# A change to a kernel

A Trainium2 kernel in raw Bass. Each change is traced through the code before it is run; then its result is given, and at the end why.

## The inputs

The reference program's inputs, by name, type and shape:

~~~text
L0_attn_x: float32 [4, 512, 256]
L0_attn_Wq: float32 [256, 2048]
L0_attn_Wkv: float32 [256, 1024]
L0_attn_Wo: float32 [2048, 256]
L0_ffn_SU_ug: float32 [256]
L0_ffn_SU_dp: float32 [1024]
L0_ffn_Wscale_ug: float32 [2048]
L0_ffn_Wscale_dp: float32 [256]
L0_ffn_W_up: float32 [1024, 256]
L0_ffn_W_gate: float32 [1024, 256]
L0_ffn_W_down: float32 [256, 1024]
L1_attn_w_attn: float32 [256, 768]
L1_attn_w_proj: float32 [256, 256]
L1_ffn_w_gate: float32 [256, 8]
L1_ffn_w_gate_up: float32 [8, 256, 256]
L1_ffn_w_down: float32 [8, 128, 256]
L1_ffn_w_sh_gate_up: float32 [256, 1024]
L1_ffn_w_sh_down: float32 [512, 256]
~~~

## The kernel

This version passes the check below. Parts that the changes do not touch are left out, as marked.

~~~python
from contextlib import ExitStack
import numpy as np
import concourse.bass as bass
from concourse import mybir
ALU = mybir.AluOpType
ACT = mybir.ActivationFunctionType
F32 = mybir.dt.float32
BF16 = mybir.dt.bfloat16
F32R = mybir.dt.float32r
U32 = mybir.dt.uint32
AX = mybir.AxisListType.X
P = 128
B, T, D = 4, 512, 256
TT = T // P
# ... lines 15 to 36 left out
class Attention:
    def __init__(self, name, groups, dh, rope, shared_kv):
# ... lines 39 to 48 left out
        self.stacks = 5 if dh == 64 else 2
FIRST = Attention("a0", G0, DH, True, True)
SECOND = Attention("a1", G1, D1, False, False)
def build(nc, x, Wq, Wkv, Wo, SU_ug, SU_dp, Ws_ug, Ws_dp, W_up, W_gate, W_down, w_attn, w_proj,
          w_router, w_gate_up, w_down, w_sh_gate_up, w_sh_down, c_ident, c_had, c_rope, c_mask, c_experts, c_rest, out):
    with ExitStack() as ctx:
# ... lines 55 to 92 left out
                dve.bn_aggr(moments[:, r, :], stats[:, r, :]).then_inc(stats_done, 1)
            dve.wait_ge(stats_done, h * TT + TT)
            dve.tensor_scalar(var[:, 2 * n:2 * n + 2], moments[:, 2 * n:2 * n + 2, 1], EPS, None, ALU.add).then_inc(var_ready, 1)
            dve.wait_ge(rstd_ready, h + 1)
            for r in tiles:
                at = x_all[:, b * TT + r, :]
                dve.tensor_scalar(at, at, moments[:, r, 0:1], rstd[:, r:r + 1], ALU.subtract, ALU.mult).then_inc(normed, 1)
        def root(pool, b, var_ready, rstd_ready):
            for n in range(2):
                pool.wait_ge(var_ready, b * 2 + n + 1)
                pool.tensor_tensor(rstd[:, 2 * n:2 * n + 2], var[:, 2 * n:2 * n + 2], half[:, 0:2], ALU.pow).then_inc(rstd_ready, 1)
        def fetch_x(sp, stage, normed, fetch_more=None):
            sp.wait_ge(x_in, 16)
            with sp.Fori(0, B - 1) as b:
                if fetch_more:
                    fetch_more(sp, b)
                sp.wait_ge(x_turned, (stage * B + b) * KC + KC)
                sp.dma_start(x_cur[:], x_all[:, bass.ts(b + 1, TT), :]).then_inc(x_loaded, 16)
            if fetch_more:
                fetch_more(sp, B - 1)
            sp.wait_ge(x_turned, (stage * B + B) * KC)
            sp.wait_ge(normed, TT)
            sp.dma_start(x_cur[:], x_all[:, 0:TT, :]).then_inc(x_loaded, 16)
            sp.wait_ge(x_loaded, 16 * (B + 1) + stage * B * 16)
        def round_x(act, n, banks):
            for kc in range(KC):
                act.wait_ge(x_turned, n * KC + kc + 1)
                act.copy(x_t[0][:, kc, :], banks[kc][:]).then_inc(x_rounded, 1)
        def rest_x(dve, n, banks):
            for kc in range(KC):
                dve.wait_ge(x_rounded, n * KC + kc + 1)
                dve.tensor_tensor(x_t[1][:, kc, :], banks[kc][:], x_t[0][:, kc, :].bitcast(F32),
                                  ALU.subtract).then_inc(x_t_ready, 1)
        with ExitStack() as st:
            mask32 = sb("mask32", [P, P], F32, st)
            const_in = sem("const_in")
            with nc.Block() as block:
                @block.sync
                def _(sp):
                    sp.dma_start(ident[:], c_ident).then_inc(const_in, 16)
                    sp.dma_start(rest_rows[:], c_rest).then_inc(const_in, 16)
                    sp.dma_start(mask32[:], c_mask).then_inc(const_in, 16)
                    sp.dma_start(x_cur[:], x.rearrange("b (t p) d -> b p t d", p=P)[0]).then_inc(x_loaded, 16)
                @block.vector
                def _(dve):
                    dve.memset(half[:], -0.5)
                    dve.wait_ge(const_in, 16 * 3)
                    dve.tensor_copy(ident16[:], ident[:])
                    dve.tensor_copy(mask16[:], mask32[:])
        def attention(a, stage, load_weights, first_loads, loads, raw, out_weights, scale, fetch_more=None, split_more=None):
            with ExitStack() as st:
                def tmp(name, shape, dt=F32):
                    return sb(f"{a.name}_{name}", shape, dt, st)
                def asem(name):
                    return sem(f"{a.name}_{name}")
                GR, NPV = a.groups, a.pv_groups
                NT = 3 * HEADS
                QK = HEADS + a.kv_heads
                out_tiles = GR * NPV
                width = max(a.cols, NARROW)
                w_qkv = [tmp(f"w_qkv{n}", [P, KC, GR, width], F32R) for n in range(2)]
                w_out = tmp("w_out", [P, out_tiles, D]) if out_weights is None else out_weights
                if a.rope:
                    rope = tmp("rope", [P, 2, TT, DH])
                    q_cos = tmp("q_cos", [P, 2, a.qk_cols])
                    q_sin = tmp("q_sin", [P, 2, a.qk_cols])
                KEYS = a.per_tile if a.shared_kv else HEADS
                qk = tmp("qk", [P, TT, HEADS + KEYS, a.rows])
                v_next = tmp("v_next", [P, TT, a.kv_heads, a.rows])
                v = tmp("v", [P, TT, a.kv_heads, a.rows])
                q_t = tmp("q_t", [P, a.q_stacks, T], F32R)
                k_t = [tmp(f"k_t{n}", [P, T], F32R) for n in range(2)]
                signed = None if a.shared_kv else tmp("signed", [P, T], F32R)
                probs = tmp("probs", [P, 2, PROBS])
                probs_t = tmp("probs_t", [P, HEADS, PROBS])
                nmax = tmp("nmax", [P, 2, TT])
                rowsum = tmp("rowsum", [P, 2, TT])
                rinv = tmp("rinv", [P, 2, TT])
                o_t = tmp("o_t", [P, out_tiles, T])
                if raw is None:
# ... lines 173 to 179 stand in the diff
                    asem(n) for n in ("projected", "qk_read", "v_read", "qk_ready", "v_ready"))
                qk_turned, qk_rounded, qk_t_ready = asem("qk_turned"), asem("qk_rounded"), asem("qk_t_ready")
                scored, maxed, exped, inverted, normalised = (
                    asem(n) for n in ("scored", "maxed", "exped", "inverted", "normalised"))
                turned, probs_t_ready, pv_done, o_ready = (
                    asem(n) for n in ("turned", "probs_t_ready", "pv_done", "o_ready"))
                out_done, sums, stats_done, var_ready, rstd_ready, normed = (
# ... lines 187 to 193 stand in the diff
                C_PV = NPV
# ... lines 195 to 201 stand in the diff
                    with eng.Fori(0, B) as b:
                        group(b, 0, b * GR, True, False)
                        with eng.Fori(1, GR - 1) as g:
                            group(b, g, b * GR + g, False, False)
                        group(b, GR - 1, b * GR + (GR - 1), False, True)
                @block.sync
                def _(sp):
                    if load_weights:
                        load_weights(sp, w_raw, w_out, rope, loaded, others_loaded, out_loaded)
                    if fetch_more:
                        fetch_more(sp, None)
                    fetch_x(sp, stage, normed, fetch_more if split_more else None)
                @block.tensor
                def _(pe):
                    def project(i, t, g):
                        pe.wait_ge(qk_read, i * TT + t + C_PROJ)
                        pe.wait_ge(v_read, i * TT + t + C_PROJ)
                        n, terms = 0, 3 * KC
                        for s, m in PARTS:
                            for kc in range(KC):
                                mm = pe.matmul(misc[:, 0:width], x_t[s][:, kc, t * P:(t + 1) * P], w_qkv[m][:, kc, g, :],
                                               start=(n == 0), stop=(n == terms - 1))
                                n += 1
                        mm.then_inc(projected, 1)
                    def turn_qk(i, after=None):
                        if a.rope:
                            pe.wait_ge(qk_ready, i * TT + TT + C_QK)
                        else:
                            pe.wait_ge(qk_read, i * TT + TT + C_PROJ)
                        for n in range(a.turned):
                            at = 0 if n else HEADS
                            at += (n - 1) * a.per_tile if n else 0
# ... lines 234 to 239 stand in the diff
                                src = qk[:, t, at:at + a.per_tile, :].rearrange("p h r -> p (h r)")
                                mm = pe.transpose(qk_bank[n][:, t * P:(t + 1) * P], src, ident[:])
                            mm.then_inc(qk_turned, 1)
                    def score(i, h):
                        pe.wait_ge(qk_t_ready, i * a.stacks + (2 + h if a.shared_kv else 2))
                        at = 0 if a.q_stacks > 1 else h * a.rows
                        rows = P if a.q_stacks > 1 else a.rows
                        for c, tiles in enumerate(SCORE_BANKS):
                            pe.wait_ge(exped, i * NT + 3 * (h - 1) + c + 1 + C_EXP)
                            for t, col in tiles:
                                n = (t + 1) * P
                                wide = max(n, NARROW)
                                for m in range(2):
                                    pe.matmul(s_bank[c][:, col:col + wide],
                                              q_t[at:at + rows, h if a.q_stacks > 1 else 0, t * P:(t + 1) * P],
                                              k_t[m][at:at + rows, 0:wide], start=(m == 0), stop=False)
                                mm = pe.matmul(s_bank[c][:, col + n - P:col + n], ident16[:], mask16[:],
                                               start=False, stop=True)
                            mm.then_inc(scored, 1)
# ... lines 259 to 265 stand in the diff
                                for t in range(kt, TT):
                                    mm = pe.transpose(t_bank[c][:, col + (t - kt) * P:col + (t - kt + 1) * P],
                                                      probs[:, h % 2, PROB_AT[t] + kt * P:PROB_AT[t] + (kt + 1) * P],
                                                      ident[:])
# ... lines 270 to 276 stand in the diff
                                at = (h % a.per_tile) * a.rows
                                w = (TT - kt) * P
                                mm = pe.matmul(pv_bank[at:at + a.rows, kt * P:T], v[:, kt, h % a.kv_heads, :],
                                               probs_t[:, h, TURN_AT[kt]:TURN_AT[kt] + w],
                                               start=(kt == 0), stop=(kt == TT - 1))
                        mm.then_inc(pv_done, 1)
                    def group(b, g, i, first, last):
                        if first and NPV == 1:
                            pe.wait_ge(sums, b * TT + C_SUM)
# ... lines 286 to 296 stand in the diff
                        if not first:
# ... lines 298 to 303 stand in the diff
                            score(i, 2)
                            turn(i, 1)
                            project(i + 1, 1, ng)
                            project(i + 1, 2, ng)
                            if NPV == 2:
                                turn(i, 2)
                            project(i + 1, 3, ng)
                        elif NPV == 1:
                            score(i, 2)
                            project(i + 1, 1, ng)
                            turn(i, 1)
                            project(i + 1, 2, ng)
                            project(i + 1, 3, ng)
                        else:
                            project(i + 1, 1, ng)
                            score(i, 2)
                            project(i + 1, 2, ng)
                            turn(i, 1)
                            project(i + 1, 3, ng)
                            turn(i, 2)
                        score(i, 3)
                        turn_qk(i + 1, i)
                        if NPV == 1:
                            turn(i, 2)
                        if NPV == 2:
                            if first:
                                pe.wait_ge(sums, b * TT + C_SUM)
                            pv(i, 0)
                        score(i + 1, 0)
                        if last:
                            turn(i, 3, i + 1)
                            score(i + 1, 1)
                            pv(i, NPV - 1)
                            pe.wait_ge(o_ready, i * NPV + NPV + C_O)
# ... lines 338 to 343 stand in the diff
                                        mm = pe.matmul(dst[:, (t % 2) * D:(t % 2) * D + D], o_t[:, k, t * P:(t + 1) * P],
                                                       w_out[:, k, :], start=(k == 0), stop=(k == out_tiles - 1))
                                mm.then_inc(out_done, 1)
                    pe.sem_inc(qk_turned, C_TURNQK)
                    pe.sem_inc(turned, C_TURN)
                    pe.sem_inc(pv_done, C_PV)
                    pe.sem_inc(out_done, C_OUT)
                    pe.sem_inc(out_loaded, 1)
                    if stage == 0:
                        turn_x(pe, 0, t_bank)
                        pe.wait_ge(x_t_ready, KC)
                    pe.wait_ge(w_split, 1)
                    for t in range(TT):
                        project(0, t, 0)
                    turn_qk(0)
                    pe.wait_ge(w_split, GR)
                    score(0, 0)
                    score(0, 1)
                    over_groups(pe, group)
                @block.scalar
# ... lines 364 to 371 stand in the diff
                        act.wait_ge(qk_turned, i * a.turned + n + 1 + C_TURNQK)
                        if n == 0:
                            act.copy(k_t[0][:], qk_bank[0][:]).then_inc(qk_rounded, 1)
                        elif a.shared_kv:
                            for j in range(2):
                                act.copy(q_t[0:64, 2 * (n - 1) + j, :], t_bank[n][64 * j:64 * j + 64, :]).then_inc(qk_rounded, 1)
                        else:
                            act.activation(signed[:], qk_bank[n][:], ACT.Copy, scale=rest_rows[:, 1:2]).then_inc(
                                qk_rounded, 1)
                    def exp(i, h, banks=range(3)):
                        act.wait_ge(turned, i * NT + 3 * (h - 2) + 3 + C_TURN)
                        for c, tiles in [(c, SCORE_BANKS[c]) for c in banks]:
                            act.wait_ge(maxed, i * NT + 3 * h + c + 1)
                            for t, col in tiles:
                                w, s = (t + 1) * P, STAT_AT[t]
                                e = act.activation(probs[:, h % 2, PROB_AT[t]:PROB_AT[t] + w], s_bank[c][:, col:col + w],
                                                   ACT.Exp, bias=nmax[:, h % 2, s:s + 1],
                                                   accum_out=rowsum[:, h % 2, s:s + 1])
                            e.then_inc(exped, 1)
                    def take_turned(i, h):
                        if h % a.per_tile == 0:
                            act.wait_ge(pv_done, (i - 1) * NPV + h // a.per_tile + 1 + C_PV)
                        for c, w in enumerate(TURN_WIDTH):
                            act.wait_ge(turned, i * NT + 3 * h + c + 1 + C_TURN)
                            act.copy(probs_t[:, h, 512 * c:512 * c + w], t_bank[c][:, 0:w]).then_inc(probs_t_ready, 1)
                    def take_pv(b, g, i, n):
                        act.wait_ge(pv_done, i * NPV + n + 1 + C_PV)
                        act.wait_ge(out_done, b * 2 + C_OUT)
                        act.copy(o_t[:, g * NPV + n, :], pv_bank[:]).then_inc(o_ready, 1)
                    def group(b, g, i, first, last):
                        if not first:
                            exp(i, 0)
                            take_turned(i - 1, 3)
                            exp(i, 1)
                            take_pv(b, g - 1, i - 1, NPV - 1)
                        if last:
                            round_x(act, stage * B + b + 1, t_bank)
                        if first:
                            take_turned(i, 0)
                            take_turned(i, 1)
                            read_v(i + 1, 0)
                            exp(i, 2)
                            read_v(i + 1, 1)
                            read_v(i + 1, 2)
                            if NPV == 2:
                                take_turned(i, 2)
                            read_v(i + 1, 3)
                        elif NPV == 1:
                            take_turned(i, 0)
                            read_v(i + 1, 0)
                            exp(i, 2)
                            read_v(i + 1, 1)
                            take_turned(i, 1)
                            read_v(i + 1, 2)
                            read_v(i + 1, 3)
                        else:
                            read_v(i + 1, 0)
                            take_turned(i, 0)
                            read_v(i + 1, 1)
                            exp(i, 2)
                            read_v(i + 1, 2)
                            take_turned(i, 1)
                            read_v(i + 1, 3)
                            take_turned(i, 2)
                        exp(i, 3, [0, 1])
                        round_qk(i + 1, 0)
                        round_qk(i + 1, 1)
                        exp(i, 3, [2])
                        if NPV == 1:
                            take_turned(i, 2)
                        if NPV == 2:
                            take_pv(b, g, i, 0)
                            round_qk(i + 1, 2)
                        if last:
                            exp(i + 1, 0)
                            take_turned(i, 3)
                            exp(i + 1, 1)
                            take_pv(b, g, i, NPV - 1)
                    act.sem_inc(exped, C_EXP)
                    act.sem_inc(v_read, C_PROJ)
                    act.sem_inc(o_ready, C_O)
                    act.sem_inc(probs_t_ready, C_PT)
                    def round_weights(g):
                        act.activation(w_qkv[0][:, :, g, 0:HEADS * a.dh], w_raw[:, :, g, 0:HEADS * a.dh], ACT.Copy, scale=scale)
                        act.copy(w_qkv[0][:, :, g, HEADS * a.dh:], w_raw[:, :, g, HEADS * a.dh:]).then_inc(w_rounded, 1)
                    if stage == 0:
                        round_x(act, 0, t_bank)
                    act.wait_ge(loaded if stage == 0 else early_in, first_loads)
                    round_weights(0)
                    act.wait_ge(padded, 1)
                    for t in range(TT):
                        read_v(0, t)
                    if stage == 0:
                        act.wait_ge(others_loaded, loads)
                    for g in range(1, GR):
                        round_weights(g)
                    for n in range(a.turned):
                        round_qk(0, n)
                    exp(0, 0)
                    exp(0, 1)
                    over_groups(act, group)
                @block.vector
                def _(dve):
                    def take_qk(i, t):
                        dve.wait_ge(projected, i * TT + t + 1)
                        src = misc[:, 0:a.qk_cols].rearrange("p (h d) -> p h d", h=QK)
                        if not a.rope:
                            if t == 0:
                                dve.wait_ge(qk_turned, i * a.turned + C_TURNQK)
                            dve.tensor_copy(qk[:, t, :, 0:a.dh], src)
                            dve.tensor_copy(qk[:, t, :, a.dh:], src).then_inc(qk_read, 1)
                            return
                        dve.wait_ge(qk_ready, i * TT + t - 1 + C_QK)
                        hd = DH // 2
                        cos = rope[:, 0, t:t + 1, :].to_broadcast([P, QK, DH])
                        sin_lo = rope[:, 1, t:t + 1, 0:hd].to_broadcast([P, QK, hd])
                        sin_hi = rope[:, 1, t:t + 1, hd:DH].to_broadcast([P, QK, hd])
                        by_cos = q_cos[:, t % 2, :].rearrange("p (h d) -> p h d", h=QK)
                        by_sin = q_sin[:, t % 2, :].rearrange("p (h d) -> p h d", h=QK)
                        dve.tensor_tensor(by_cos, src, cos, ALU.mult)
                        dve.tensor_tensor(by_sin[:, :, 0:hd], src[:, :, hd:DH], sin_lo, ALU.mult)
                        dve.tensor_tensor(by_sin[:, :, hd:DH], src[:, :, 0:hd], sin_hi, ALU.mult).then_inc(qk_read, 1)
                    def maxima(i, h):
                        for c, tiles in enumerate(SCORE_BANKS):
                            dve.wait_ge(scored, i * NT + 3 * h + c + 1)
                            for t, col in tiles:
                                s = STAT_AT[t]
                                m = dve.tensor_reduce(nmax[:, h % 2, s:s + 1], s_bank[c][:, col:col + (t + 1) * P], AX,
                                                      ALU.max, negate=True)
                            m.then_inc(maxed, 1)
                    def normalise(i, h):
                        dve.wait_ge(exped, i * NT + 3 * h + 3 + C_EXP)
                        dve.reciprocal(rinv[:, h % 2, :], rowsum[:, h % 2, :]).then_inc(inverted, 1)
                        dve.wait_ge(inverted, i * HEADS + h + 1)
                        for t in reversed(range(TT)):
                            s = STAT_AT[t]
                            at = probs[:, h % 2, PROB_AT[t]:PROB_AT[t] + (t + 1) * P]
                            m = dve.tensor_scalar(at, at, rinv[:, h % 2, s:s + 1], None, ALU.mult)
                        m.then_inc(normalised, 1)
                    def rest_qk(i, n):
                        if n == 0:
                            dve.wait_ge(qk_rounded, i * a.stacks + 1)
                            dve.tensor_tensor(k_t[1][:], qk_bank[0][:], k_t[0][:].bitcast(F32),
                                              ALU.subtract).then_inc(qk_t_ready, 1)
                        elif a.shared_kv:
                            for j in range(2):
                                h = 2 * (n - 1) + j
                                dve.wait_ge(qk_rounded, i * a.stacks + 2 * n + 1)
                                dve.tensor_tensor(q_t[64:128, h, :], t_bank[n][64 * j:64 * j + 64, :],
                                                  q_t[0:64, h, :].bitcast(F32), ALU.subtract).then_inc(qk_t_ready, 1)
                        else:
                            dve.wait_ge(qk_rounded, i * a.stacks + 2)
                            dve.scalar_tensor_tensor(q_t[:, 0, :], qk_bank[n][:], rest_rows[:, 0:1], signed[:].bitcast(F32),
                                                     ALU.mult, ALU.add).then_inc(qk_t_ready, 1)
# ... lines 526 to 535 stand in the diff
                            take_qk(i + 1, 0)
                        if not first:
                            normalise(i, 1)
                        if not first and NPV == 2:
                            take_qk(i + 1, 1)
                        maxima(i, 2)
                        if first or NPV == 1:
                            take_qk(i + 1, 1)
                        take_qk(i + 1, 2)
                        if NPV == 1:
                            take_qk(i + 1, 3)
                        normalise(i, 2)
                        if NPV == 2:
                            take_qk(i + 1, 3)
                        maxima(i, 3)
                        rest_qk(i + 1, 0)
                        rest_qk(i + 1, 1)
                        normalise(i, 3)
                        maxima(i + 1, 0)
                        if last:
                            if NPV == 2:
                                rest_qk(i + 1, 2)
                            maxima(i + 1, 1)
                            normalise(i + 1, 0)
                            normalise(i + 1, 1)
                            for n, src in enumerate((misc, pv_bank)):
                                dve.wait_ge(out_done, b * 2 + n + 1 + C_OUT)
                                for t in (2 * n, 2 * n + 1):
                                    dve.tensor_tensor(x_all[:, b * TT + t, :], src[:, (t % 2) * D:(t % 2) * D + D],
                                                      x_all[:, b * TT + t, :], ALU.add).then_inc(sums, 1)
                                norm_rows(dve, b, n, sums, b * TT + 2 * n + 2 + C_SUM, stats_done, var_ready, rstd_ready, normed)
                    dve.sem_inc(qk_read, C_PROJ)
                    dve.sem_inc(sums, C_SUM)
                    if a.rows != a.dh:
                        dve.memset(v_next[:, :, :, a.dh:], 0.0).then_inc(padded, 1)
                    else:
                        dve.sem_inc(padded, 1)
                    def rest_weights(g):
                        q = slice(0, HEADS * a.dh)
                        dve.wait_ge(w_rounded, g + 1)
                        dve.scalar_tensor_tensor(w_qkv[1][:, :, g, q], w_raw[:, :, g, q], scale,
                                                 w_qkv[0][:, :, g, q].bitcast(F32), ALU.mult, ALU.subtract)
                        dve.tensor_tensor(w_qkv[1][:, :, g, HEADS * a.dh:], w_raw[:, :, g, HEADS * a.dh:],
                                          w_qkv[0][:, :, g, HEADS * a.dh:].bitcast(F32), ALU.subtract).then_inc(w_split, 1)
                    if stage == 0:
                        rest_x(dve, 0, t_bank)
                        dve.wait_ge(loaded, first_loads)
                    rest_weights(0)
                    for t in range(TT):
                        take_qk(0, t)
                    for g in range(1, GR):
                        rest_weights(g)
                    for n in range(a.turned):
                        rest_qk(0, n)
                    dve.wait_ge(x_in, 16)
                    maxima(0, 0)
                    maxima(0, 1)
                    normalise(0, 0)
                    normalise(0, 1)
                    over_groups(dve, group)
                @block.gpsimd
                def _(pool):
                    def add_rotated(i, t):
                        pool.wait_ge(qk_read, i * TT + t + 1 + C_PROJ)
                        if t == 0:
                            pool.wait_ge(qk_turned, i * a.turned + C_TURNQK)
                        pool.tensor_tensor(qk[:, t, 0:QK, :].rearrange("p h d -> p (h d)"), q_cos[:, t % 2, :],
                                           q_sin[:, t % 2, :], ALU.add)
                        pool.tensor_tensor(qk[:, t, QK, :], q_cos[:, t % 2, HEADS * DH:], q_sin[:, t % 2, HEADS * DH:],
                                           ALU.add).then_inc(qk_ready, 1)
                    def place_v(i):
# ... lines 607 to 613 stand in the diff
                            for t in range(TT):
                                add_rotated(i + 1, t)
                        if split_more and (first or last):
                            split_more(pool, b, last)
                        if last:
                            root(pool, b, var_ready, rstd_ready)
                    pool.sem_inc(qk_ready, C_QK)
                    if split_more:
                        pool.sem_inc(w2_split, 1)
                    pool.sem_inc(v_ready, C_V)
                    if a.rope:
                        for t in range(TT):
                            add_rotated(0, t)
                    over_groups(pool, group)
        def load_first(sp, w_qkv, w_out, rope, loaded, others_loaded, out_loaded):
            qd = HEADS * DH
            sp.dma_start(rope[:], c_rope.rearrange("s (t p) d -> p s t d", p=P)).then_inc(loaded, 16)
            for groups, done in ((slice(0, 1), loaded), (slice(1, G0), others_loaded)):
                for kc in range(KC):
                    rows = slice(kc * P, (kc + 1) * P)
                    for src, first, n, at in ((Wq, 0, qd, 0), (Wkv, 0, DH, qd), (Wkv, HK * DH, DH, qd + DH)):
                        sp.dma_start(w_qkv[:, kc, groups, at:at + n],
                                     src[rows, first + groups.start * n:first + groups.stop * n].rearrange(
                                         "p (g c) -> p g c", c=n)).then_inc(done, 16)
            sp.dma_start(x_all[:], x.rearrange("b (t p) d -> p (b t) d", p=P)).then_inc(x_in, 16)
            sp.dma_start(w_out[:], Wo.rearrange("(k p) n -> p k n", p=P)).then_inc(out_loaded, 16)
        w_rows = early[:, 0:2 * MT * D].rearrange("p (r k) -> p r k", k=D)
        wd_rows = early[:, 2 * MT * D:].rearrange("p (r k) -> p r k", k=INTER)
        FIRST_ROWS = 3 + 5
        had = sb("had", [P, 2, P])
        ws_ug = sb("ws_ug", [P, 2 * MT])
        ws_dp = sb("ws_dp", [P, KC])
        su_ug = sb("su_ug", [P, KC])
        su_dp = sb("su_dp", [P, MT])
        def fetch_rows(sp, _):
            sp.dma_start(had[:], c_had.rearrange("s p k -> p s k")).then_inc(early_in, 16)
            with nc.allow_non_contiguous_dma(reason="small vectors to columns"):
                sp.dma_start(ws_ug[:], Ws_ug.rearrange("(r p) -> p r", p=P)).then_inc(early_in, 16)
                sp.dma_start(ws_dp[:], Ws_dp.rearrange("(r p) -> p r", p=P)).then_inc(early_in, 16)
                sp.dma_start(su_ug[:], SU_ug.rearrange("(r p) -> p r", p=P)).then_inc(early_in, 16)
                sp.dma_start(su_dp[:], SU_dp.rearrange("(r p) -> p r", p=P)).then_inc(early_in, 16)
            sp.dma_start(w_rows[:, 0:MT, :], W_up.rearrange("(r p) k -> p r k", p=P)).then_inc(early_in, 16)
            sp.dma_start(w_rows[:, MT:2 * MT, :], W_gate.rearrange("(r p) k -> p r k", p=P)).then_inc(early_in, 16)
            sp.dma_start(wd_rows, W_down.rearrange("(r p) k -> p r k", p=P)).then_inc(early_in, 16)
        def prepare_first(f_up, f_gate, f_down):
            with ExitStack() as st:
                def tmp(name, shape, dt=F32):
                    return sb(name, shape, dt, st)
                w_t = tmp("w_t", [P, KC, 2 * INTER])
                wd_t = tmp("wd_t", [P, MT, D])
                wd_t2 = tmp("wd_t2", [P, MT, D])
                prep_scaled, prep_turned, prep_out = (sem(f"prep_{s}") for s in ("scaled", "turned", "out"))
                prep_had, prep_mixed, prep_dve, prep_rounded = (sem(f"prep_{s}") for s in ("had", "mixed", "dve", "rounded"))
                with nc.Block() as block:
                    @block.vector
                    def _(dve):
                        dve.wait_ge(early_in, 16 * FIRST_ROWS)
                        for r in range(2 * MT):
                            dve.tensor_scalar(w_rows[:, r, :], w_rows[:, r, :], ws_ug[:, r:r + 1], None,
                                              ALU.mult).then_inc(prep_scaled, 1)
                        for r in range(KC):
                            dve.tensor_scalar(wd_rows[:, r, :], wd_rows[:, r, :], ws_dp[:, r:r + 1], None,
                                              ALU.mult).then_inc(prep_scaled, 1)
                        dve.tensor_scalar(su_ug[:], su_ug[:], D ** -0.5, None, ALU.mult).then_inc(prep_dve, 1)
                        dve.tensor_scalar(su_dp[:], su_dp[:], 0.5 * INTER ** -0.5, None, ALU.mult).then_inc(prep_dve, 1)
                        dve.wait_ge(prep_out, 12)
                        src, dst, n = wd_t, wd_t2, 0
                        h = 1
                        while h < MT:
                            a = src[:].rearrange("p (j s h) d -> p j s (h d)", s=2, h=h)
                            o = dst[:].rearrange("p (j s h) d -> p j s (h d)", s=2, h=h)
                            if n:
                                dve.wait_ge(prep_mixed, 2 * n)
                            dve.tensor_tensor(o[:, :, 0, :], a[:, :, 0, :], a[:, :, 1, :], ALU.add).then_inc(prep_mixed, 1)
                            dve.tensor_tensor(o[:, :, 1, :], a[:, :, 0, :], a[:, :, 1, :], ALU.subtract).then_inc(prep_mixed, 1)
                            src, dst, h, n = dst, src, 2 * h, n + 1
                        dve.wait_ge(prep_dve, 2)
                        for i in range(2):
                            for kc in range(KC):
                                for c in range(INTER // 512):
# ... lines 694 to 708 left out
                    def _(act):
                        for n in range(8):
                            i, kc, c = n // 4, (n // 2) % 2, n % 2
                            act.wait_ge(prep_turned, n + 1)
                            act.copy(w_t[:, kc, i * INTER + c * 512:i * INTER + (c + 1) * 512],
                                     bank[n % 4][:]).then_inc(prep_out, 1)
                        for n in range(4):
                            act.wait_ge(prep_turned, 8 + n + 1)
                            act.copy(wd_t[:, 2 * n:2 * n + 2, :].rearrange("p c d -> p (c d)"), bank[n % 4][:]).then_inc(prep_out, 1)
# ... lines 718 to 765 left out
        def feed_forward(name, stage, units, experts, unit_weights, down, store, w_router=None, zero_early=None, fetch_early=None):
            with ExitStack() as st:
# ... lines 768 to 858 left out
                def _(act):
                    with act.Fori(0, B) as b:
                        def round_hidden(u):
                            act.wait_ge(product_ready, b * units + u + 1 + C_UNIT)
                            act.copy(hidden[0][:, u % RING, :], product[:, u % 2, :]).then_inc(rounded, 1)
# ... lines 864 to 875 left out
                def _(dve):
# ... lines 877 to 879 left out
                    with dve.Fori(0, B) as b:
# ... lines 881 to 924 left out
                        def gather(step, halves=range(2)):
                            for n in halves:
# ... lines 927 to 929 left out
                                for t in (2 * n, 2 * n + 1):
# ... lines 931 to 934 left out
                                    elif step < experts:
# ... lines 936 to 999 left out
        def fetch_experts(sp, b):
            if b is None:
# ... lines 1002 to 1011 left out
        def split_experts(pool, b, last):
            pool.wait_ge(w2_loaded, b * 64 + 64)
            kinds = KINDS[1:] if last else KINDS[:1]
# ... lines 1015 to 1020 left out
            pool.wait_ge(w2_rounded, b * 2 + last + 1)
# ... lines 1022 to 1066 left out
~~~

## The check

Each version is built for the chip and then run in the instruction-level simulator with its race detector on. The run must end, and the outputs must be finite and agree with the reference within bounds. A version can fail by a data race, a semaphore race, a deadlock, NaN or inf, wrong values, a read of memory that it has not written, or a refusal by the build. The simulator fills memory that was never written with NaN and refuses most reads of bytes that still belong to an earlier tile.

## Change 1, to the kernel above

~~~diff
--- before.py
+++ after.py
@@ -173,7 +173,7 @@
                     raw = o_t[:].rearrange("p k t -> p (k t)")[:, 0:KC * GR * width]
                 w_raw = raw.rearrange("p (k g c) -> p k g c", k=KC, g=GR)
                 s_bank, t_bank, pv_bank, misc = bank[0:3], bank[3:6], bank[6], bank[7]
-                qk_bank = t_bank if NPV == 2 else (misc, pv_bank)
+                qk_bank = (t_bank[0], t_bank[1], misc) if NPV == 2 else (misc, pv_bank)
                 loaded, others_loaded, out_loaded, padded, w_rounded, w_split = (
                     asem(n) for n in ("loaded", "others_loaded", "out_loaded", "padded", "w_rounded", "w_split"))
                 projected, qk_read, v_read, qk_ready, v_ready = (
@@ -187,7 +187,7 @@
                     asem(n) for n in ("out_done", "sums", "stats_done", "var_ready", "rstd_ready", "normed"))
                 C_PROJ = 1
                 C_QK = 2
-                C_V = 1
+                C_V = TT
                 C_TURNQK = a.turned
                 C_EXP = 3
                 C_TURN = 6
@@ -195,7 +195,7 @@
                 C_O = 1
                 C_OUT = 2
                 C_PT = 3
-                TURNED_READ = [1, 3, 5]
+                TURNED_READ = [1, 3]
                 C_SUM = TT
                 block = st.enter_context(nc.Block())
                 def over_groups(eng, group):
@@ -234,6 +234,8 @@
                             if NPV == 1:
                                 pe.wait_ge(v_read, i * TT + TT + C_PROJ)
                                 pe.wait_ge(o_ready, (i - 1) * NPV + C_O if after is not None else C_O)
+                            elif n == 2:
+                                pe.wait_ge(v_read, i * TT + TT + C_PROJ)
                             elif after is not None:
                                 pe.wait_ge(probs_t_ready, after * NT + 3 * 2 + n + 1 + C_PT)
                             for t in range(TT):
@@ -259,7 +261,7 @@
                     def turn(i, h, after_qk=None):
                         pe.wait_ge(normalised, i * HEADS + h + 1)
                         for c, tiles in enumerate(TURN_BANKS):
-                            if NPV == 2 and after_qk is not None:
+                            if NPV == 2 and after_qk is not None and c < 2:
                                 pe.wait_ge(qk_t_ready, after_qk * a.stacks + TURNED_READ[c])
                             pe.wait_ge(probs_t_ready, i * NT + 3 * (h - 1) + c + 1 + C_PT)
                             for kt, col in tiles:
@@ -270,7 +272,7 @@
                             mm.then_inc(turned, 1)
                     def pv(i, n):
                         pe.wait_ge(probs_t_ready, i * NT + 3 * (n + 1) * a.per_tile + C_PT)
-                        pe.wait_ge(v_ready, i + 1 + C_V)
+                        pe.wait_ge(v_ready, i * TT + TT + C_V)
                         pe.wait_ge(o_ready, i * NPV + n + C_O)
                         for kt in range(TT):
                             for h in range(n * a.per_tile, (n + 1) * a.per_tile):
@@ -286,11 +288,16 @@
                         ng = 0 if last else g + 1
                         if first:
                             pe.wait_ge(sums, b * TT - TT + 2 + C_SUM)
-                        if not last:
+                        if not last and (first or NPV == 1):
+                            if NPV == 2:
+                                pe.wait_ge(qk_t_ready, (i + 1) * a.stacks)
                             project(i + 1, 0, ng)
                         if not first:
                             turn(i - 1, 3, i)
                             score(i, 1)
+                        if NPV == 2 and not first and not last:
+                            pe.wait_ge(qk_t_ready, (i + 1) * a.stacks)
+                            project(i + 1, 0, ng)
                         if last:
                             pe.wait_ge(probs_t_ready, i * NT + C_PT)
                             turn_x(pe, stage * B + b + 1, t_bank)
@@ -298,6 +305,7 @@
                             pv(i - 1, NPV - 1)
                         if last:
                             pe.wait_ge(x_t_ready, (stage * B + b + 2) * KC)
+                            pe.wait_ge(qk_t_ready, (i + 1) * a.stacks)
                             project(i + 1, 0, ng)
                         turn(i, 0, i if first else None)
                         if first:
@@ -338,6 +346,7 @@
                             pe.wait_ge(qk_read, (i + 2) * TT + C_PROJ)
                             pe.wait_ge(v_read, (i + 2) * TT + C_PROJ)
                             pe.wait_ge(out_loaded, 16 * (stage == 0) + 1)
+                            pe.wait_ge(qk_t_ready, (i + 2) * a.stacks)
                             for n, dst in enumerate((misc, pv_bank)):
                                 for t in (2 * n, 2 * n + 1):
                                     for k in range(out_tiles):
@@ -364,8 +373,7 @@
                 def _(act):
                     def read_v(i, t):
                         act.wait_ge(qk_read, i * TT + t + 1 + C_PROJ)
-                        if t == 0:
-                            act.wait_ge(v_ready, i + C_V)
+                        act.wait_ge(v_ready, (i - 1) * TT + t + 1 + C_V)
                         act.copy(v_next[:, t, :, 0:a.dh], misc[:, a.qk_cols:a.cols].rearrange(
                             "p (h d) -> p h d", h=a.kv_heads)).then_inc(v_read, 1)
                     def round_qk(i, n):
@@ -526,10 +534,13 @@
                     def group(b, g, i, first, last):
                         if NPV == 2 and not first:
                             rest_qk(i, 2)
-                        if not last:
+                        if not last and (first or NPV == 1):
                             take_qk(i + 1, 0)
                         if not first:
                             maxima(i, 1)
+                        if NPV == 2 and not first and not last:
+                            take_qk(i + 1, 0)
+                        if not first:
                             normalise(i, 0)
                         if last:
                             rest_x(dve, stage * B + b + 1, t_bank)
@@ -607,7 +618,8 @@
                         pool.wait_ge(v_read, i * TT + TT + C_PROJ)
                         pool.wait_ge(pv_done, i * NPV + C_PV)
                         pool.sem_inc(passed, 1)
-                        pool.tensor_copy(v[:], v_next[:]).then_inc(v_ready, 1)
+                        for t in range(TT):
+                            pool.tensor_copy(v[:, t], v_next[:, t]).then_inc(v_ready, 1)
                     def group(b, g, i, first, last):
                         place_v(i)
                         if a.rope:
~~~

### Trace

1. The hunks, in order.
- `qk_bank` for `NPV == 2` becomes `(t_bank[0], t_bank[1], misc)`: the third bank moves from bank 5 to bank 7.
- `C_V` goes from 1 to `TT` = 4 (semaphore `v_ready`).
- `TURNED_READ` goes from three entries to two.
- `turn_qk`: for `n == 2`, a wait on `v_read` replaces the one on `probs_t_ready`.
- `turn`: the `qk_t_ready` wait applies only to `c < 2`.
- `pv`: the `v_ready` target becomes `i * TT + TT + C_V`.
- PE `group`: `project(i + 1, 0, ng)` moves in middle groups, with new `qk_t_ready` waits, also before the output matmuls.
- `read_v`: waits on `v_ready` per tile.
- DVE `group`: `take_qk(i + 1, 0)` moves after `maxima(i, 1)` in middle groups.
- `place_v`: four copies, one increment of `v_ready` each.

2. Which attention has `NPV == 2`? FIRST has `shared_kv` and rope. `turn_qk` loops over `a.turned`, and `take_pv`, `round_qk(i + 1, 2)` and `rest_qk(i, 2)` appear under `NPV == 2`. With `stacks` = 5 the rounded tensors are k and four heads; the pair index `2 * (n - 1) + j` covers heads 0 to 3 for n = 1, 2. So FIRST turns three banks, n = 0, 1, 2, and has `NPV == 2`. SECOND uses `(misc, pv_bank)`, as before.

3. `v_ready` counts. The initial `pool.sem_inc(v_ready, C_V)` gives 4. `read_v(0, t)` waits for -4 + t + 1 + 4 = t + 1, so 1 to 4: met. `read_v(1, t)` waits for t + 5, met by the t-th copy of `place_v(0)`. For `i = 0`, `pv` waits for 8, that is, all four copies. A middle group i = 2 gives `pv` 16 = 4 + 3 × 4. These counts are consistent, and a copy of `v[:, t]` from `v_next[:, t]` is an SBUF-to-SBUF copy of equal shape on Pool, which is legal.

4. Is `misc` free when `turn_qk(0)` writes it at n = 2? The new wait is `v_read` >= 0 + 4 + 1 = 5: the initial `C_PROJ` = 1 plus four `read_v`. The earlier `qk_ready` wait follows `add_rotated`, which follows `qk_read`, so DVE's reads of `misc` are done as well. The transposes into `misc` are safe.

5. Who reads that third bank? The readers are printed and unchanged. ACT, `round_qk`, for `a.shared_kv`: `act.copy(q_t[0:64, 2 * (n - 1) + j, :], t_bank[n][64 * j:64 * j + 64, :])`. DVE, `rest_qk`: `dve.tensor_tensor(q_t[64:128, h, :], t_bank[n][64 * j:64 * j + 64, :], ...)`. Both name `t_bank[n]`, not `qk_bank[n]`. For n = 1 the two names agree on bank 4. For n = 2 the reader takes `t_bank[2]`, bank 5, while PE wrote `qk_bank[2]`, which is `misc`, bank 7. No hunk alters those lines. The q of heads 2 and 3 is never read from where it was put.

6. What is in bank 5 at the first such read? In stage 0, PE runs `turn_x(pe, 0, t_bank)`, `project(0, t, 0)` four times, `turn_qk(0)`, then `score(0, 0)` and `score(0, 1)`. The body of `turn_x` is left out, but its readers `round_x` and `rest_x` use `banks[kc]` for kc in `range(KC)`, and `x_turned` counts KC per batch; KC is D // P = 2 by `x_all` of D = 256 columns, so banks 3 and 4 are what it serves. `project` writes `misc`. `turn_qk(0)` writes bank 3, bank 4 and bank 7. The scores go to `s_bank`, banks 0 to 2. Nothing printed puts data in bank 5 before `turn(0, 0, 0)` at c = 2 in the first group.

7. Can `turn(0, 0, 0)` reach bank 5 before that read? It waits for `normalised` >= 1. DVE runs `rest_qk(0, 2)` in its prologue before `normalise(0, 0)`, and `rest_qk(0, 2)` waits for `qk_rounded` >= 0 + 4 + 1 = 5, which needs the first ACT copy of n = 2 (the rounded count is 1 + 2 + 1 = 4 after that one, 5 after both). So ACT's reads of bank 5 come first on every schedule. The setup block ahead of stage 0 uses only DMA into SBUF, a memset and SBUF copies. Bank 5 is therefore still unwritten when ACT reads `t_bank[2][0:64, :]`; the simulator's fill there is NaN.

8. Do the new PE waits hang before that point? The prologue contains none of the new `qk_t_ready` waits; `turn_qk(0)`'s wait of 5 on `v_read` needs `read_v(0, 0..3)`, which step 3 shows are satisfied once `qk_read` climbs. In group 0 the wait `qk_t_ready` >= 5 is met by `rest_qk(0, 0..2)` in DVE's prologue. In a middle group, `rest_qk(i, 2)` stands first in DVE's `group`, before `maxima(i, 1)`, so `(i + 1) * 5` comes with no dependence on the moved `project`. The DVE order `maxima(i, 1)`, `take_qk(i + 1, 0)` matches PE's `score(i, 1)`, `project(i + 1, 0, ng)`. In the last group `rest_qk(i + 1, 2)` precedes the output matmuls' wait and depends only on `score(i + 1, 0)`. No cycle is found.

9. Is there a later race? Group 0, ACT `round_qk(1, 2)` reads bank 5, then group 1, PE `turn(0, 3, 1)` writes bank 5 at c = 2. With `c < 2` the wait of 5 stacks is gone; the waits left are `normalised` >= 4, `probs_t_ready` and `qk_t_ready` up to 1 × 5 + 3 = 8. None covers heads 2 and 3 of group 1, whose counts are 9 and 10. So reader and writer of bank 5 are unordered there, a data race and a PSUM bank collision, which the Trainium skill's PSUM page describes as an error the hardware does not arbitrate. It comes a full group after step 7's read.

10. Weighing. The counts, the moved projection and the per-tile copies hold. The fault met first, and certain on every schedule, is ACT's prologue read of `t_bank[2]` for heads 2 and 3, which no instruction has yet written, since the transposes went to `misc`. The forecast is a failure by a read of never-written PSUM; its NaN would otherwise run into `q_t` and the scores, and the race of step 9 would follow.

Verdict before the run: it reads memory that it has not written, or goes out of bounds (chance of passing: 2 in 100).

### Result

The version read memory that it had not written, or went out of bounds.

~~~text
RuntimeError: Attempt to read data for psum tensor bank5 (id: 6) accessed memory that's uninitialized
~~~

## Trying a fix

Steps 5 to 7 found this fault. The message's `bank5` is `t_bank[2]`, which ACT's `round_qk(0, 2)` reads while PE's transposes went to `misc`. Both readers, in `round_qk` and `rest_qk`, have to name `qk_bank[n]`; that also removes the race of step 9.

~~~diff
--- before.py
+++ after.py
@@ -383,5 +383,5 @@
                         elif a.shared_kv:
                             for j in range(2):
-                                act.copy(q_t[0:64, 2 * (n - 1) + j, :], t_bank[n][64 * j:64 * j + 64, :]).then_inc(qk_rounded, 1)
+                                act.copy(q_t[0:64, 2 * (n - 1) + j, :], qk_bank[n][64 * j:64 * j + 64, :]).then_inc(qk_rounded, 1)
                         else:
                             act.activation(signed[:], qk_bank[n][:], ACT.Copy, scale=rest_rows[:, 1:2]).then_inc(
@@ -526,5 +526,5 @@
                                 h = 2 * (n - 1) + j
                                 dve.wait_ge(qk_rounded, i * a.stacks + 2 * n + 1)
-                                dve.tensor_tensor(q_t[64:128, h, :], t_bank[n][64 * j:64 * j + 64, :],
+                                dve.tensor_tensor(q_t[64:128, h, :], qk_bank[n][64 * j:64 * j + 64, :],
                                                   q_t[0:64, h, :].bitcast(F32), ALU.subtract).then_inc(qk_t_ready, 1)
                         else:
~~~

Writer and both readers now share `misc` for n = 2. Its next writers, `project(i + 1, 0, ng)` and the output matmuls, wait for all five `qk_t_ready` increments of the group, and bank 5 is left to `turn` alone. No count or allocation changes. The remaining risk is a second fault, in the per-tile `v_ready` counts or in the moved projection, that the early read hid; the recount finds none. Chance of passing: 90 in 100.

The patched version passed the check.

The run confirms that the two readers, patched together, pass the check; neither line was tested alone, and the patched version was not run on a chip. The patch cures the fault and adds no wait. It keeps the whole change, and no other printed reader takes q for `n == 2` from `t_bank`. The race of step 9 was never shown by a message; that its bank is now left to `turn` rests on the code, and on the left-out `turn_x` keeping to banks 3 and 4.

## Why change 1 failed

The deciding rule is the check's refusal to read memory that was never written. Before the change `qk_bank` was `t_bank` for `NPV == 2`, so both names meant one bank and the waits on `qk_turned` guarded the bytes that were read. A chip would be harmed: the Trainium skill's PSUM page says that data persists from earlier kernels and reads as 0.0 in a fresh process, so heads 2 and 3 would take stale values or zeros as q (not run).

The trace in hindsight. The forecast was right, and by the real cause. Steps 5 to 7 decided it and hold. Step 8 is false in "depends only on `score(i + 1, 0)`": `rest_qk(i + 1, 2)` also waits for `qk_rounded` >= (i + 1) × 5 + 5, so for ACT's `round_qk(i + 1, 2)`. Step 6 rested on the left-out body of `turn_x`, and step 9 on the left-out `TURN_BANKS`; the message agrees with step 6. The race of step 9 did not show in a run, since the read came first, and the patched version has no q reader on that bank. It keeps the waits of the change, so its pass bears out step 8's finding of no deadlock, for the simulator.

To carry over. When a change moves one entry of a PSUM bank tuple, check that each reader still opens the bank that its producer now writes, above all a reader that names the list which the tuple used to alias; a semaphore raised by the producer says nothing about which bank the reader opens.
